# Attention block in raw Bass: where the residual add, the output stores and the residual reloads sit in the eight-step schedule

A Trainium2 kernel in raw Bass, reviewed for correctness before it was run.

## The reference

~~~python
import numpy as np
import jax
import jax.numpy as jnp
def _softmax(x, axis=-1):
    return jax.nn.softmax(x, axis=axis)
def _gelu(x):
    return jax.nn.gelu(x, approximate=True)
def _silu(x):
    return jax.nn.silu(x)
def _sigmoid(x):
    return jax.nn.sigmoid(x)
def _layernorm(x, axis=-1, eps=1e-5):
    m = jnp.mean(x, axis=axis, keepdims=True)
    v = jnp.var(x, axis=axis, keepdims=True)
    return (x - m) / jnp.sqrt(v + eps)
def _scatter_add(tgt, idx, src, axis=0):
    return tgt.at[idx].add(src)
def _segment_sum(src, seg, n):
    return jax.ops.segment_sum(src, seg, n)
kernel_name = 'mk_conv_seq_d1_conv_nchw256_124839'
def setup_inputs(seed: int = 0):
    np.random.seed(seed)
    _w = jnp.asarray
    def _rec_inputs():
        import jax
        import jax.numpy as jnp
        _gk = jax.random.key(seed)
        x = 7.22e-05 + 1 * jax.random.normal(jax.random.fold_in(_gk, 1), (32, 256, 32, 32), jnp.float32)
        return x
    x = _rec_inputs()
    def _L0_conv_setup():
        import jax, jax.numpy as jnp
        import numpy as np
        EPS = 1e-05
        GROUPS = 8
        def group_norm(x, w, b):
            B, C, H, W = x.shape
            xg = x.reshape(B, GROUPS, C // GROUPS, H, W)
            mu = xg.mean(axis=(2, 3, 4), keepdims=True)
            var = xg.var(axis=(2, 3, 4), keepdims=True)
            xn = ((xg - mu) * jax.lax.rsqrt(var + EPS)).reshape(B, C, H, W)
            return xn * w[None, :, None, None] + b[None, :, None, None]
        key = jax.random.key(seed)
        ks = jax.random.split(key, 6)
        B, C, H, W = (32, 256, 32, 32)
        x = jax.random.normal(ks[0], (B, C, H, W), dtype=jnp.float32)
        norm_w = jnp.ones((C,), dtype=jnp.float32)
        norm_b = jnp.zeros((C,), dtype=jnp.float32)
        qkv_w = jax.random.normal(ks[1], (3 * C, C), dtype=jnp.float32) * C ** (-0.5)
        proj_w = jax.random.normal(ks[2], (C, C), dtype=jnp.float32) * C ** (-0.5)
        proj_b = jnp.zeros((C,), dtype=jnp.float32)
        return {'x': x, 'norm_w': norm_w, 'norm_b': norm_b, 'qkv_w': qkv_w, 'proj_w': proj_w, 'proj_b': proj_b}
    _L0_conv_all = _L0_conv_setup()
    _L0_conv_in = {k: v for k, v in _L0_conv_all.items() if k in ('norm_w', 'norm_b', 'qkv_w', 'proj_w', 'proj_b', )}
    del _L0_conv_all
    return {
        "x": x,
        "L0_conv_norm_w": _L0_conv_in["norm_w"],
        "L0_conv_norm_b": _L0_conv_in["norm_b"],
        "L0_conv_qkv_w": _L0_conv_in["qkv_w"],
        "L0_conv_proj_w": _L0_conv_in["proj_w"],
        "L0_conv_proj_b": _L0_conv_in["proj_b"],
    }
def reference(x, L0_conv_norm_w, L0_conv_norm_b, L0_conv_qkv_w, L0_conv_proj_w, L0_conv_proj_b):
    import jax
    import jax.numpy as jnp
    def _L0_conv_ref(x, norm_w, norm_b, qkv_w, proj_w, proj_b):
        import jax, jax.numpy as jnp
        import numpy as np
        EPS = 1e-05
        GROUPS = 8
        def group_norm(x, w, b):
            B, C, H, W = x.shape
            xg = x.reshape(B, GROUPS, C // GROUPS, H, W)
            mu = xg.mean(axis=(2, 3, 4), keepdims=True)
            var = xg.var(axis=(2, 3, 4), keepdims=True)
            xn = ((xg - mu) * jax.lax.rsqrt(var + EPS)).reshape(B, C, H, W)
            return xn * w[None, :, None, None] + b[None, :, None, None]
        B, C, H, W = x.shape
        N = H * W
        h = group_norm(x, norm_w, norm_b)
        qkv = jnp.einsum('oc,bchw->bohw', qkv_w, h)
        q, k, v = jnp.split(qkv, 3, axis=1)
        q = q.reshape(B, C, N).transpose(0, 2, 1)
        k = k.reshape(B, C, N)
        v = v.reshape(B, C, N).transpose(0, 2, 1)
        attn = jnp.einsum('bnc,bcm->bnm', q, k) * C ** (-0.5)
        attn = jax.nn.softmax(attn, axis=-1)
        out = jnp.einsum('bnm,bmc->bnc', attn, v)
        out = out.transpose(0, 2, 1).reshape(B, C, H, W)
        proj = jnp.einsum('oc,bchw->bohw', proj_w, out) + proj_b[None, :, None, None]
        return x + proj
    def _gn(v, G=32, eps=1e-5):
        B_, C_, H_, W_ = v.shape
        g = v.reshape(B_, G, C_ // G, H_, W_)
        m = jnp.mean(g, axis=(2, 3, 4), keepdims=True)
        s = jnp.var(g, axis=(2, 3, 4), keepdims=True)
        return ((g - m) / jnp.sqrt(s + eps)).reshape(v.shape)
    def _ln_c(v, eps=1e-6):
        m = jnp.mean(v, axis=1, keepdims=True)
        s = jnp.var(v, axis=1, keepdims=True)
        return (v - m) / jnp.sqrt(s + eps)
    def _ln_t(v, eps=1e-5):
        m = jnp.mean(v, axis=-1, keepdims=True)
        s = jnp.var(v, axis=-1, keepdims=True)
        return (v - m) / jnp.sqrt(s + eps)
    def _to_tokens(v):
        B_, C_, H_, W_ = v.shape
        return v.reshape(B_, C_, H_ * W_).transpose(0, 2, 1)
    def _from_tokens(t, like):
        B_, C_, H_, W_ = like.shape
        return t.transpose(0, 2, 1).reshape(B_, C_, H_, W_)
    x = _L0_conv_ref(x, L0_conv_norm_w, L0_conv_norm_b, L0_conv_qkv_w, L0_conv_proj_w, L0_conv_proj_b)
    return x
_drawn_inputs = setup_inputs
def setup_inputs(seed=0):
    import zlib
    import numpy as np
    out = dict(_drawn_inputs(seed))
    spreads = {'L0_conv_norm_w': (1.0, 0.2), 'L0_conv_norm_b': (0.0, 0.1), 'L0_conv_proj_b': (0.0, 0.1)}
    factors = {}
    for name, (base, spread) in spreads.items():
        noise = np.random.default_rng([zlib.crc32(name.encode()), seed]).standard_normal(out[name].shape)
        drawn = base * np.exp(spread * noise) if base else spread * noise
        out[name] = jnp.asarray(drawn.astype(out[name].dtype))
    for name, factor in factors.items():
        out[name] = (out[name] * factor).astype(out[name].dtype)
    return out
~~~

## The kernel before

This version deadlocked:

~~~text
DeadlockException: Deadlock detected!
simulate(): machine quiescent with 43 timeline(s) still parked — deadlock:
  core 0 I-1729: parked on DeviceAcquire { device: Engine { engine: PE, component: WAIT_STAGE }, role: OTHER, parts: DeviceParts { mask: 65535, mode: 0 } }
  core 0 I-1729: parked on SemWait { wait: SyncWait { sync_type: semaphore, id: 139, ant_name: Some("exp_done"), wait_mode: sem_ge_imm, wait_value: Some(6), wait_reg: None }, receive_overhead_ns: 29 }
  core 0 I-1730: parked on DeviceAcquire { device: Engine { engine: PE, component: WAIT_STAGE }, role: OTHER, parts: DeviceParts { mask: 65535, mode: 0 } }
  core 0 I-1731: parked on DeviceAcquire { device: Engine { engine: PE, component: WAIT_STAGE }, role: OTHER, parts: DeviceParts { mask: 65535, mode: 0 } }
  core 0 I-1732: parked on DeviceAcquire { device: Engine { engine: PE, component: WAIT_STAGE }, role: OTHER, parts: DeviceParts { mask: 65535, mode: 0 } }
  core 0 I-1733: parked on DeviceAcquire { device: Engine { engine: PE, component: WAIT_STAGE }, role: OTHER, parts: DeviceParts { mask: 65535, mode: 0 } }
  core 0 I-1734: parked on DeviceAcquire { device: Engine { engine: PE, component: WAIT_STAGE }, role: OTHER, parts: DeviceParts { mask: 65535, mode: 0 } }
  core 0 I-1735: parked on DeviceAcquire { device: Engine { engine: PE, component: WAIT_STAGE }, role: OTHER, parts: DeviceParts { mask: 65535, mode: 0 } }
[cut]
~~~

~~~python
from contextlib import ExitStack
import concourse.bass as bass
from concourse import mybir
ALU = mybir.AluOpType
ACT = mybir.ActivationFunctionType
AX_X = mybir.AxisListType.X
F32 = mybir.dt.float32
F32R = mybir.dt.float32r
P = 128
GROUPS = 8
EPS = 1e-5
DMA_INC = 16
BANK = 512
STEPS = 8
PV_LAG = 5
def positive(count):
    return not isinstance(count, int) or count > 0
def within(value, end):
    return not isinstance(value, int) or 0 <= value < end
def attention_block(nc, x, norm_w, norm_b, qkv_w, proj_w, proj_b, out):
    B, C, N = x.shape
    CT = C // P
    KB = N // P
    HALVES = N // BANK
    QB = BANK // P
    SCALE = float(C) ** -0.5
    GROUP = C // GROUPS
    OT = 3 * C // P
    LAST = B * STEPS
    assert KB == STEPS and HALVES == 2 and CT == 2 and P % GROUP == 0 and B % 2 == 0
    x_v = x.rearrange("b (t p) n -> b p t n", p=P)
    x_half = x.rearrange("b (t p) (h n) -> b h p t n", p=P, h=HALVES)
    out_half = out.rearrange("b (t p) (h n) -> b h p t n", p=P, h=HALVES)
    with ExitStack() as ctx:
        def sb(name, shape, dt=F32):
            return ctx.enter_context(nc.sbuf_tensor(name, shape, dt))
        def ps(name, shape):
            return ctx.enter_context(nc.psum_tensor(name, shape, F32))
        def sem(name):
            return ctx.enter_context(nc.semaphore(name))
        qkv_rows = sb("qkv_rows", [P, OT, C])
        proj_rows = sb("proj_rows", [P, CT, C])
        projT = sb("projT", [P, CT, C])
        mixw_hi = sb("mixw_hi", [P, CT, C], F32R)
        mixw_lo = sb("mixw_lo", [P, CT, C], F32R)
        valw_hi = sb("valw_hi", [P, CT, C], F32R)
        valw_lo = sb("valw_lo", [P, CT, C], F32R)
        gain_w = sb("gain_w", [P, CT])
        gain_b = sb("gain_b", [P, CT])
        out_b = sb("out_b", [P, CT])
        ident = sb("ident", [P, P])
        group_mean = sb("group_mean", [P, P])
        minus_half = sb("minus_half", [P, CT])
        x_sb = sb("x_sb", [P, 2, CT, N])
        bn = sb("bn", [P, CT, HALVES, 6])
        chan = sb("chan", [P, CT, 2])
        mu = sb("mu", [P, 2, CT])
        dev = sb("dev", [P, CT])
        dev2 = sb("dev2", [P, CT])
        spread = sb("spread", [P, CT])
        var_eps = sb("var_eps", [P, CT])
        rstd = sb("rstd", [P, CT])
        gain = sb("gain", [P, CT])
        h_hi = sb("h_hi", [P, 2, CT, N], F32R)
        h_lo = sb("h_lo", [P, 2, CT, N], F32R)
        mix_hi = sb("mix_hi", [P, CT, N], F32R)
        mix_lo = sb("mix_lo", [P, CT, N], F32R)
        val_hi = sb("val_hi", [P, KB, C], F32R)
        val_lo = sb("val_lo", [P, KB, C], F32R)
        neg_max = sb("neg_max", [P, 2])
        row_sum = sb("row_sum", [P, 2])
        row_inv = sb("row_inv", [P, 2])
        probs = sb("probs", [P, 2, N])
        pT_hi = sb("pT_hi", [P, HALVES, KB, BANK], F32R)
        pT_lo = sb("pT_lo", [P, HALVES, KB, BANK], F32R)
        y = sb("y", [P, HALVES, CT, BANK])
        ps_scores = ps("ps_scores", [P, N])
        ps_turn = ps("ps_turn", [P, KB, P])
        ps_task = ps("ps_task", [P, 2, BANK])
        ps_out = ps("ps_out", [P, CT, BANK])
        qkv_loaded = sem("qkv_loaded")
        proj_loaded = sem("proj_loaded")
        vectors_loaded = sem("vectors_loaded")
        x_loaded = [sem("x_loaded_even"), sem("x_loaded_odd")]
        again_loaded = [sem("again_loaded_0"), sem("again_loaded_1")]
        stored = [sem("stored_0"), sem("stored_1")]
        zeroed = sem("zeroed")
        ident_ready = sem("ident_ready")
        half_ready = sem("half_ready")
        mean_zeroed = sem("mean_zeroed")
        const_ready = sem("const_ready")
        projT_done = sem("projT_done")
        projT_ready = sem("projT_ready")
        mixw_done = sem("mixw_done")
        valw_done = sem("valw_done")
        fold_hi = sem("fold_hi")
        fold_lo = sem("fold_lo")
        bn_ready = sem("bn_ready")
        chan_ready = sem("chan_ready")
        mean_done = sem("mean_done")
        dev_ready = sem("dev_ready")
        dev2_ready = sem("dev2_ready")
        spread_ready = sem("spread_ready")
        var_done = sem("var_done")
        var_ready = sem("var_ready")
        rstd_ready = sem("rstd_ready")
        gain_ready = sem("gain_ready")
        centred = sem("centred")
        h_hi_ready = sem("h_hi_ready")
        h_full = sem("h_full")
        h_ready = sem("h_ready")
        task_done = sem("task_done")
        task_hi = sem("task_hi")
        task_lo = sem("task_lo")
        scores_done = sem("scores_done")
        max_ready = sem("max_ready")
        exp_done = sem("exp_done")
        inv_ready = sem("inv_ready")
        probs_ready = sem("probs_ready")
        turn_done = sem("turn_done")
        pT_hi_ready = sem("pT_hi_ready")
        pT_lo_ready = sem("pT_lo_ready")
        pv_done = sem("pv_done")
        y_ready = sem("y_ready")
        def tasks(g):
            return g + 3
        def task_target(i, mix, val):
            if i < 2 or i >= 6:
                half = 1 if i < 2 else 0
                return mix[:, i % 2, half * BANK:(half + 1) * BANK]
            return val[:, 2 * (i - 2):2 * (i - 2) + 2]
        def turned(pT, blk):
            return pT[:, blk // QB, :, (blk % QB) * P:(blk % QB + 1) * P]
        def held(eng, count):
            if not isinstance(count, int):
                eng.compute_val(count)
            return count
        def over_images(eng, image, tail):
            for b in range(2):
                image(b, b, 0, 0)
            with eng.Fori(1, B // 2 - 1) as pair:
                first = eng.snap(pair * (2 * STEPS))
                for odd in range(2):
                    image(pair * 2 + odd, odd, first + odd * STEPS, pair)
            for b in range(B - 2, B):
                image(b, b % 2, b * STEPS, b // 2)
            tail(B, 0, B * STEPS, B // 2)
        block = ctx.enter_context(nc.Block())
        @block.sync
        def _(sp):
            def load_x(b, odd):
                sp.dma_start(x_sb[:, odd], x_v[b]).then_inc(x_loaded[odd], DMA_INC)
            load_x(0, 0)
            sp.dma_start(qkv_rows[:], qkv_w.rearrange("(t p) c -> p t c", p=P)).then_inc(qkv_loaded, DMA_INC)
            sp.dma_start(proj_rows[:], proj_w.rearrange("(t p) c -> p t c", p=P)).then_inc(proj_loaded, DMA_INC)
            for tile, vector in ((gain_w, norm_w), (gain_b, norm_b), (out_b, proj_b)):
                sp.dma_start(tile[:], vector.rearrange("(t p) -> p t", p=P),
                             allow_slow_non_contiguous=True).then_inc(vectors_loaded, DMA_INC)
            load_x(1, 1)
            def load_again(b, half):
                if positive(b):
                    sp.wait_ge(stored[half], DMA_INC * b)
                sp.dma_start(y[:, half], x_half[b, half]).then_inc(again_loaded[half], DMA_INC)
            def store(b, half):
                sp.wait_ge(y_ready, CT * (HALVES * b + half + 1))
                sp.dma_start(out_half[b, half], y[:, half]).then_inc(stored[half], DMA_INC)
            def image(b, odd, g, pair):
                if within(b + 2, B):
                    sp.wait_ge(h_ready, CT * (b + 1))
                    load_x(b + 2, odd)
                load_again(b, 0)
                if positive(b):
                    store(b - 1, 1)
                load_again(b, 1)
                store(b, 0)
            def tail(b, odd, g, pair):
                store(b - 1, 1)
            over_images(sp, image, tail)
            for half in range(HALVES):
                sp.wait_ge(stored[half], DMA_INC * B)
        @block.gpsimd
        def _(pool):
            nc.gpsimd.memset(ident[:], 0.0).then_inc(zeroed, 1)
            pool.wait_ge(zeroed, 1)
            nc.gpsimd.affine_select(out=ident[:], in_=ident[:], compare_op=ALU.not_equal, fill=1.0, base=0,
                                    pattern=[[-1, P]], channel_multiplier=1).then_inc(ident_ready, 1)
            def normalise(c, odd, steps):
                pool.wait_ge(vectors_loaded, 3 * DMA_INC)
                pool.wait_ge(var_ready, c + 1)
                nc.gpsimd.tensor_tensor(rstd[:], var_eps[:], minus_half[:], ALU.pow).then_inc(rstd_ready, 1)
                pool.wait_ge(rstd_ready, c + 1)
                nc.gpsimd.tensor_tensor(gain[:], rstd[:], gain_w[:], ALU.mult).then_inc(gain_ready, 1)
                pool.wait_ge(vectors_loaded, 3 * DMA_INC)
                pool.wait_ge(gain_ready, c + 1)
                for t in range(CT):
                    nc.gpsimd.tensor_scalar(x_sb[:, odd, t], x_sb[:, odd, t], mu[:, odd, t:t + 1],
                                            gain[:, t:t + 1], ALU.subtract, ALU.mult).then_inc(centred, 1)
                all_centred = held(pool, CT * (c + 1))
                scores_before = held(pool, steps - STEPS)
                pool.wait_ge(vectors_loaded, 3 * DMA_INC)
                if positive(scores_before):
                    pool.wait_ge(scores_done, scores_before)
                pool.wait_ge(centred, all_centred)
                for t in range(CT):
                    nc.gpsimd.tensor_scalar(h_hi[:, odd, t], x_sb[:, odd, t], gain_b[:, t:t + 1], None,
                                            ALU.add).then_inc(h_hi_ready, 1)
                pool.wait_ge(vectors_loaded, 3 * DMA_INC)
                pool.wait_ge(h_hi_ready, CT * (c + 1))
                for t in range(CT):
                    nc.gpsimd.tensor_scalar(x_sb[:, odd, t], x_sb[:, odd, t], gain_b[:, t:t + 1], None,
                                            ALU.add).then_inc(h_full, 1)
                for t in range(CT):
                    pool.wait_ge(h_full, CT * c + t + 1)
                    nc.gpsimd.tensor_tensor(h_lo[:, odd, t], x_sb[:, odd, t], h_hi[:, odd, t].bitcast(F32),
                                            ALU.subtract).then_inc(h_ready, 1)
            pool.wait_ge(half_ready, 1)
            normalise(0, 0, 0)
            def image(b, odd, g, pair):
                if within(b + 1, B):
                    normalise(b + 1, 1 - odd, g + STEPS)
            over_images(pool, image, lambda *_: None)
        @block.scalar
        def _(act):
            act.wait_ge(projT_done, 1)
            nc.scalar.copy(projT[:], ps_scores[:, 0:CT * C]).then_inc(projT_ready, 1)
            act.wait_ge(mixw_done, 1)
            nc.scalar.mul(mixw_hi[:], ps_turn[:, 0:4], SCALE).then_inc(fold_hi, 1)
            act.wait_ge(valw_done, 1)
            nc.scalar.copy(valw_hi[:], ps_turn[:, 4:8]).then_inc(fold_hi, 1)
            def task_high(b, i, g):
                act.wait_ge(task_done, tasks(g))
                nc.scalar.copy(task_target(i, mix_hi, val_hi), ps_task[:, i % 2]).then_inc(task_hi, 1)
            task_high(-1, 6, -2)
            task_high(-1, 7, -1)
            def step(b, i, g):
                if within(g - 1, LAST):
                    act.wait_ge(turn_done, g)
                    blk = (i - 1) % STEPS
                    nc.scalar.copy(turned(pT_hi, blk), ps_turn[:]).then_inc(pT_hi_ready, 1)
                if within(g, LAST):
                    act.wait_ge(max_ready, g + 1)
                    nc.scalar.activation(probs[:, i % 2], ps_scores[:], ACT.Exp, bias=neg_max[:, i % 2:i % 2 + 1],
                                         accum_out=row_sum[:, i % 2:i % 2 + 1]).then_inc(exp_done, 1)
                if within(g + 2, LAST):
                    task_high(b, i, g)
            def image(b, odd, g, pair):
                for i in range(STEPS):
                    step(b, i, g + i)
            over_images(act, image, lambda b, odd, g, pair: step(b, 0, g))
        @block.vector
        def _(dve):
            nc.vector.memset(minus_half[:], -0.5).then_inc(half_ready, 1)
            nc.vector.memset(group_mean[:], 0.0).then_inc(mean_zeroed, 1)
            dve.wait_ge(mean_zeroed, 1)
            for k in range(P // GROUP):
                members = slice(k * GROUP, (k + 1) * GROUP)
                nc.vector.memset(group_mean[members, members], 1.0 / GROUP).then_inc(const_ready, 1)
            dve.wait_ge(fold_hi, 1)
            nc.vector.scalar_tensor_tensor(mixw_lo[:], ps_turn[:, 0:4], SCALE, mixw_hi[:].bitcast(F32),
                                           ALU.mult, ALU.subtract).then_inc(fold_lo, 1)
            dve.wait_ge(fold_hi, 2)
            nc.vector.tensor_tensor(valw_lo[:], ps_turn[:, 4:8], valw_hi[:].bitcast(F32),
                                    ALU.subtract).then_inc(fold_lo, 1)
            def channel_stats(c, odd, pair, t):
                if t == 0:
                    dve.wait_ge(x_loaded[odd], DMA_INC * (pair + 1))
                for k in range(HALVES):
                    nc.vector.bn_stats(bn[:, t, k], x_sb[:, odd, t, k * BANK:(k + 1) * BANK]).then_inc(bn_ready, 1)
                before = held(dve, c)
                all_stats = held(dve, HALVES * (CT * c + t + 1))
                dve.wait_ge(x_loaded[0], DMA_INC)
                if t == 0 and positive(c):
                    dve.wait_ge(spread_ready, before)
                dve.wait_ge(bn_ready, all_stats)
                nc.vector.bn_aggr(chan[:, t], bn[:, t]).then_inc(chan_ready, 1)
            def group_stats(c, odd, ps_mean):
                dve.wait_ge(mean_done, c + 1)
                nc.vector.tensor_tensor(dev[:], chan[:, :, 0], ps_mean, ALU.subtract).then_inc(dev_ready, 1)
                if positive(c - 1):
                    dve.wait_ge(centred, CT * (c - 1))
                nc.vector.tensor_copy(mu[:, odd], ps_mean).then_inc(dev_ready, 1)
                dve.wait_ge(dev_ready, 2 * (c + 1))
                nc.vector.tensor_tensor(dev2[:], dev[:], dev[:], ALU.mult).then_inc(dev2_ready, 1)
                dve.wait_ge(dev2_ready, c + 1)
                nc.vector.tensor_tensor(spread[:], dev2[:], chan[:, :, 1], ALU.add).then_inc(spread_ready, 1)
            def group_var(c, ps_var):
                dve.wait_ge(var_done, c + 1)
                if positive(c):
                    dve.wait_ge(rstd_ready, c)
                nc.vector.tensor_scalar(var_eps[:], ps_var, EPS, None, ALU.add).then_inc(var_ready, 1)
            def task_low(b, i, g):
                dve.wait_ge(task_hi, tasks(g))
                nc.vector.tensor_tensor(task_target(i, mix_lo, val_lo), ps_task[:, i % 2],
                                        task_target(i, mix_hi, val_hi).bitcast(F32), ALU.subtract).then_inc(task_lo, 1)
            for t in range(CT):
                channel_stats(0, 0, 0, t)
            group_stats(0, 0, ps_out[:, 0, 0:CT])
            group_var(0, ps_out[:, 1, 0:CT])
            for t in range(CT):
                channel_stats(1, 1, 0, t)
            task_low(-1, 6, -2)
            task_low(-1, 7, -1)
            group_stats(1, 1, ps_task[:, 0, 0:CT])
            def residual(b, half):
                dve.wait_ge(pv_done, HALVES * b + half + 1)
                dve.wait_ge(again_loaded[half], DMA_INC * (b + 1))
                for t in range(CT):
                    nc.vector.scalar_tensor_tensor(y[:, half, t], ps_out[:, t], out_b[:, t:t + 1], y[:, half, t],
                                                   ALU.add, ALU.add).then_inc(y_ready, 1)
            def step(b, i, g, odd, pair):
                s = i % 2
                if within(g, LAST):
                    dve.wait_ge(scores_done, g + 1)
                    nc.vector.tensor_reduce(neg_max[:, s:s + 1], ps_scores[:], AX_X, ALU.max,
                                            negate=True).then_inc(max_ready, 1)
                if within(g - 1, LAST):
                    blk = (i - 1) % STEPS
                    dve.wait_ge(pT_hi_ready, g)
                    nc.vector.tensor_tensor(turned(pT_lo, blk), ps_turn[:], turned(pT_hi, blk).bitcast(F32),
                                            ALU.subtract).then_inc(pT_lo_ready, 1)
                if within(g, LAST):
                    dve.wait_ge(exp_done, g + 1)
                    nc.vector.reciprocal(row_inv[:, s:s + 1], row_sum[:, s:s + 1]).then_inc(inv_ready, 1)
                    dve.wait_ge(inv_ready, g + 1)
                    nc.vector.tensor_scalar(probs[:, s], probs[:, s], row_inv[:, s:s + 1], None,
                                            ALU.mult).then_inc(probs_ready, 1)
                if within(g + 2, LAST):
                    task_low(b, i, g)
                if i == 0 and within(b + 1, B):
                    group_var(b + 1, ps_task[:, 1, 0:CT])
                if i == 0 and positive(b):
                    residual(b - 1, 1)
                if i == 4 and within(b, B):
                    residual(b, 0)
                if i in (5, 6) and within(b + 2, B):
                    channel_stats(b + 2, odd, pair + 1, i - 5)
                if i == 7 and within(b + 2, B):
                    group_stats(b + 2, odd, ps_task[:, 0, 0:CT])
            def image(b, odd, g, pair):
                for i in range(STEPS):
                    step(b, i, g + i, odd, pair)
            over_images(dve, image, lambda b, odd, g, pair: step(b, 0, g, odd, pair))
        @block.tensor
        def _(pe):
            def split_product(dst, weights, moving, start, stop):
                (w_hi, w_lo), (m_hi, m_lo) = weights, moving
                nc.tensor.matmul(dst, w_hi, m_hi, start=start, stop=False)
                nc.tensor.matmul(dst, w_hi, m_lo, start=False, stop=False)
                return nc.tensor.matmul(dst, w_lo, m_hi, start=False, stop=stop)
            pe.wait_ge(ident_ready, 1)
            pe.wait_ge(proj_loaded, DMA_INC)
            for k in range(CT):
                for t in range(CT):
                    at = k * C + t * P
                    last = nc.tensor.transpose(ps_scores[:, at:at + P], proj_rows[:, t, k * P:(k + 1) * P], ident[:])
            last.then_inc(projT_done, 1)
            pe.wait_ge(qkv_loaded, DMA_INC)
            for c in range(CT):
                for t in range(CT):
                    last = nc.tensor.matmul(ps_turn[:, 2 * c:2 * c + 2], qkv_rows[:, t, c * P:(c + 1) * P],
                                            qkv_rows[:, CT + t], start=(t == 0), stop=(t == CT - 1))
            last.then_inc(mixw_done, 1)
            pe.wait_ge(projT_ready, 1)
            for c in range(CT):
                for t in range(CT):
                    last = nc.tensor.matmul(ps_turn[:, 4 + 2 * c:6 + 2 * c], qkv_rows[:, 2 * CT + t, c * P:(c + 1) * P],
                                            projT[:, t], start=(t == 0), stop=(t == CT - 1))
            last.then_inc(valw_done, 1)
            def mean_over_groups(c, dst):
                pe.wait_ge(chan_ready, CT * (c + 1))
                nc.tensor.matmul(dst, group_mean[:], chan[:, :, 0], start=True, stop=True).then_inc(mean_done, 1)
            def var_over_groups(c, dst):
                pe.wait_ge(spread_ready, c + 1)
                nc.tensor.matmul(dst, group_mean[:], spread[:], start=True, stop=True).then_inc(var_done, 1)
            def task(b, i, g, odd):
                bank = ps_task[:, i % 2]
                if i < 2 or i >= 6:
                    half = 1 if i < 2 else 0
                    cols = slice(half * BANK, (half + 1) * BANK)
                    for k in range(CT):
                        chans = slice((i % 2) * P, (i % 2 + 1) * P)
                        last = split_product(bank, (mixw_hi[:, k, chans], mixw_lo[:, k, chans]),
                                             (h_hi[:, odd, k, cols], h_lo[:, odd, k, cols]), k == 0, k == CT - 1)
                else:
                    for m in range(2):
                        keys = slice((2 * (i - 2) + m) * P, (2 * (i - 2) + m + 1) * P)
                        for k in range(CT):
                            last = split_product(bank[:, m * C:(m + 1) * C],
                                                 (h_hi[:, odd, k, keys], h_lo[:, odd, k, keys]),
                                                 (valw_hi[:, k], valw_lo[:, k]), k == 0, k == CT - 1)
                last.then_inc(task_done, 1)
            pe.wait_ge(const_ready, P // GROUP)
            mean_over_groups(0, ps_out[:, 0, 0:CT])
            var_over_groups(0, ps_out[:, 1, 0:CT])
            pe.wait_ge(fold_lo, 2)
            pe.wait_ge(h_ready, CT)
            task(-1, 6, -2, 0)
            task(-1, 7, -1, 0)
            pe.wait_ge(task_lo, 1)
            mean_over_groups(1, ps_task[:, 0, 0:CT])
            def step(b, i, g, odd):
                if within(g, LAST):
                    if i == 0:
                        pe.wait_ge(task_lo, tasks(g - 1))
                    if i == 4:
                        pe.wait_ge(task_lo, tasks(g - 3))
                    if positive(g):
                        pe.wait_ge(exp_done, g)
                    q = slice(i * P, (i + 1) * P)
                    for half in range(HALVES):
                        cols = slice(half * BANK, (half + 1) * BANK)
                        for k in range(CT):
                            last = split_product(ps_scores[:, cols], (mix_hi[:, k, q], mix_lo[:, k, q]),
                                                 (h_hi[:, odd, k, cols], h_lo[:, odd, k, cols]), k == 0, k == CT - 1)
                    last.then_inc(scores_done, 1)
                if within(g - 1, LAST):
                    pe.wait_ge(probs_ready, g)
                    if positive(g - 1):
                        pe.wait_ge(pT_lo_ready, g - 1)
                    for m in range(KB):
                        last = nc.tensor.transpose(ps_turn[:, m], probs[:, (i - 1) % 2, m * P:(m + 1) * P], ident[:])
                    last.then_inc(turn_done, 1)
                if i == 0 and within(b + 1, B):
                    pe.wait_ge(task_lo, tasks(g - 1))
                    var_over_groups(b + 1, ps_task[:, 1, 0:CT])
                if i == 7 and within(b + 2, B):
                    pe.wait_ge(task_lo, tasks(g - 1))
                    mean_over_groups(b + 2, ps_task[:, 0, 0:CT])
                if within(g + 2, LAST):
                    pe.wait_ge(task_lo, tasks(g - 2))
                    if i == 0 and within(b + 1, B):
                        pe.wait_ge(dev_ready, 2 * (b + 2))
                    if i == 1 and within(b + 1, B):
                        pe.wait_ge(var_ready, b + 2)
                    if i == 6:
                        pe.wait_ge(h_ready, CT * (b + 2))
                    task(b, i, g, 1 - odd if i >= 6 else odd)
                products(b, i, g)
            def products(b, i, g):
                if not within(g - PV_LAG, LAST):
                    return
                quarter = (i - PV_LAG) % QB
                half = 1 if PV_LAG - QB <= i < PV_LAG else 0
                if quarter == 0:
                    pe.wait_ge(pT_lo_ready, g - 1)
                    done = CT * (HALVES * b + (half if half == 0 else -1))
                    if positive(done):
                        pe.wait_ge(y_ready, done)
                if half == 0:
                    pe.wait_ge(task_lo, tasks(g - 3))
                for m in range(2 * quarter, 2 * quarter + 2):
                    for t in range(CT):
                        chans = slice(t * P, (t + 1) * P)
                        last = split_product(ps_out[:, t], (val_hi[:, m, chans], val_lo[:, m, chans]),
                                             (pT_hi[:, half, m], pT_lo[:, half, m]), m == 0, m == KB - 1)
                if quarter == QB - 1:
                    last.then_inc(pv_done, 1)
            def image(b, odd, g, pair):
                for i in range(STEPS):
                    step(b, i, g + i, odd)
            def tail(b, odd, g, pair):
                for i in range(PV_LAG):
                    step(b, i, g + i, odd)
            over_images(pe, image, tail)
_INS = ["x", "L0_conv_norm_w", "L0_conv_norm_b", "L0_conv_qkv_w", "L0_conv_proj_w", "L0_conv_proj_b"]
def kernel(**inputs):
    import numpy as _np
    import concourse.bacc as _bacc
    from concourse import mybir as _mybir
    from concourse.bass_utils import run_bass_kernel_spmd as _run
    nc = _bacc.Bacc("TRN2", target_bir_lowering=False, num_devices=1)
    arrays, args = {}, []
    shape = inputs["x"].shape
    for name in _INS:
        a = _np.ascontiguousarray(inputs[name])
        if name == "x":
            a = a.reshape(shape[0], shape[1], shape[2] * shape[3])
        arrays[f"in_{name}_dram"] = a
        args.append(nc.dram_tensor(f"in_{name}_dram", a.shape, _mybir.dt.from_np(a.dtype), kind="ExternalInput").ap())
    flat = (shape[0], shape[1], shape[2] * shape[3])
    args.append(nc.dram_tensor("out_dram", flat, _mybir.dt.float32, kind="ExternalOutput").ap())
    attention_block(nc, *args)
    r = _run(nc, [arrays], core_ids=[0])
    return r.results[0]["out_dram"].reshape(shape)
~~~

## The change

The kernel runs group norm, attention and projection for 32 images as a software pipeline of eight query-block steps per image, with the value product trailing the scores by `PV_LAG = 5` steps. The change moves the Vector engine's residual adds to the steps where each half of the value product finishes: half 0 at step 0 and half 1 at step 4 of the following image. The sync engine then stores half by half for the previous image and reloads the same half of `y` for the current one. The Vector tail is lengthened so the last image drains.

~~~diff
--- before.py
+++ after.py
@@ -167,15 +167,15 @@
             def image(b, odd, g, pair):
                 if within(b + 2, B):
                     sp.wait_ge(h_ready, CT * (b + 1))
                     load_x(b + 2, odd)
-                load_again(b, 0)
-                if positive(b):
-                    store(b - 1, 1)
-                load_again(b, 1)
-                store(b, 0)
+                for half in range(HALVES):
+                    if positive(b):
+                        store(b - 1, half)
+                    load_again(b, half)
             def tail(b, odd, g, pair):
-                store(b - 1, 1)
+                for half in range(HALVES):
+                    store(b - 1, half)
             over_images(sp, image, tail)
             for half in range(HALVES):
                 sp.wait_ge(stored[half], DMA_INC * B)
         @block.gpsimd
@@ -327,20 +327,21 @@
                 if within(g + 2, LAST):
                     task_low(b, i, g)
                 if i == 0 and within(b + 1, B):
                     group_var(b + 1, ps_task[:, 1, 0:CT])
-                if i == 0 and positive(b):
-                    residual(b - 1, 1)
-                if i == 4 and within(b, B):
-                    residual(b, 0)
+                if i in (0, 4) and positive(b):
+                    residual(b - 1, i // 4)
                 if i in (5, 6) and within(b + 2, B):
                     channel_stats(b + 2, odd, pair + 1, i - 5)
                 if i == 7 and within(b + 2, B):
                     group_stats(b + 2, odd, ps_task[:, 0, 0:CT])
             def image(b, odd, g, pair):
                 for i in range(STEPS):
                     step(b, i, g + i, odd, pair)
-            over_images(dve, image, lambda b, odd, g, pair: step(b, 0, g, odd, pair))
+            def tail(b, odd, g, pair):
+                for i in range(PV_LAG):
+                    step(b, i, g + i, odd, pair)
+            over_images(dve, image, tail)
         @block.tensor
         def _(pe):
             def split_product(dst, weights, moving, start, stop):
                 (w_hi, w_lo), (m_hi, m_lo) = weights, moving
~~~

## The check

The check is the build for the chip, then a run in the instruction-level simulator with its race detector on. The run must end, and the outputs must be finite and agree with the reference within bounds. The ways it can end:

A. it passes
B. a data race: two accesses to the same memory (SBUF, PSUM or DRAM) that nothing orders, a PSUM bank conflict among them
C. a semaphore race: a wait that different increments can meet, or an increment or clear that is not ordered with a wait and can change what the wait sees
D. deadlock or hang: instructions wait on each other for ever, whether the build finds the cycle, the simulator stops, or the run times out
E. NaN or inf turns up in an output or on the way
F. wrong values: finite, but they differ from the reference by more than the check allows
G. a read of memory that was never written or still holds another tile's data, or an access out of bounds
H. the build refuses the kernel: no space, an operand or instruction that the hardware rules do not allow, or a check of the builder such as low-precision accumulation
I. the chip stops the program with an error

## The review, before the run

**Cause of the old deadlock.** In `products`, half 0 runs at i = 5, 6, 7 and at i = 0 of the next image. Half 1 runs at i = 1 to 4 of the next image. `pv_done` therefore reaches 2b+1 at step 0 of image b+1 and 2b+2 at step 4 of image b+1. The old `residual(b, 0)` at i = 4 of image 0 waited for `pv_done` 1, which PE gives at g = 8. PE stood at g = 6 on `exp_done` 6, as the tool message shows.

**New placement.** `residual(b - 1, i // 4)` waits for 2b-1 at i = 0 and 2b at i = 4. PE signals both within that same step. Nothing earlier in that PE step needs the Vector work that follows the residual.

**`ps_out` reuse.**
- At i = 1 PE waits for `y_ready` 4b-2, which is residual (b-1, 0), added by Vector at step 0.
- At i = 5 it waits for 4b, which is residual (b-1, 1), added at step 4.
- Both come from an earlier Vector step, so there is no cycle.

**`y` and its semaphores.**
- `store(b - 1, half)` waits for `CT * (HALVES * b + half + 1)` evaluated at b-1, matching the order of the adds.
- `load_again(b, half)` waits for `stored[half]` 16b, exactly the store just issued.
- The Trainium skill's DMA page warns about two DMAs in flight on one semaphore. Here each `stored[half]` and `again_loaded[half]` has one at a time.
- Image 0 issues only loads, and the tail issues both stores of image 31. Each half gets 32 stores, so the final wait for `DMA_INC * B` is met.

**Sync order.** `load_x(b + 2)` follows `store(b - 2, 1)` and `load_again(b - 1, 1)`, which need Vector step 4 of image b-1. Vector needs that x only at step 5 of image b. This is safe.

**Tail.** Vector runs i = 0 to 4 with b = 32, giving the last `pT_lo` and both residuals. `y_ready` ends at 128. PE waits for at most 126 there, `pT_lo_ready` 256 and `task_lo` `tasks(253)` = 256, all reached.

**`val`, single-buffered, the tightest reuse.**
- Tasks at i = 2..5 overwrite key blocks (0,1), (2,3), (4,5), (6,7). Half 1 of the old image reads those pairs at i = 1..4, one step earlier in PE order. The Scalar write waits for the later `task_done`.
- Half 0 reads each pair after `tasks(g - 3)`, which is that pair's own task.

**`pT`.** Half 0 is last read at i = 0 and rewritten at i = 1 after that step's `turn_done`. Half 1 is last read at i = 4 and rewritten at i = 5. Quarter 0 waits for `pT_lo_ready` g-1, which covers the fourth block.

**`ps_task`.** The mean in bank 0 is protected by `dev_ready` 2(b+2), and the variance in bank 1 by `var_ready` b+2. Tasks wait for `task_lo` two steps back. The PSUM page says a starting matmul clears bits over its whole bank; no other accumulation group is open in that bank then. `ps_out` keeps its two banks to itself between quarters.

**Statistics and h.** `chan` waits for `spread_ready`, `mu` for `centred`, `var_eps` for `rstd_ready`. The h slot waits for all eight scores of the image that last used it. `out_b` has no direct Vector wait, but `vectors_loaded` reaches Vector through Pool, PE and `pv_done`.

**Numerics.** The folded query-key and value-projection weights have the right orientation. The maximum is subtracted before Exp, and each split product drops only the low-by-low term. No read precedes its first write.

**Loop.** Pairs 1 to 14 cover images 2 to 29. The `within` and `positive` guards hold for all of them.

The least trusted place is the register-valued waits inside `Fori`. The earlier run stopped in image 0 and never exercised them, nor any residual or store. The arithmetic closes on every trip traced.

Chances: A 82%, B 5%, C 3%, D 5%, E 0.5%, F 2.5%, G 1%, H 0.7%, I 0.3%.

Forecast: A

## The result

The version failed with a data race.

~~~text
PsumBankConflict: PSUM bank conflict (core 0): PE WRITE(ps_scores) and the earlier DVE READ(ps_scores) both use PSUM bank 0, partitions 0-31, and nothing orders them: the earlier instruction is DVE instruction #73 and engine PE is only synchronized with DVE instructions through #72. Two engines may not access one 2048-byte PSUM bank within the same 32-partition quadrant at the same time, reads included and whether or not their bytes overlap (here partitions 0-127 on DVE and 0-127 on PE): the bank is one single-ported RAM per partition and the hardware does not arbitrate. On trn2 the NEFF runs to completion and NRT reports TRAINIUM_NC_ERROR_TYPE_PSUM_COLLISION (NRT_EXEC_COMPLETED_WITH_ERR, code 1004), a colliding read can return corrupted data and a colliding Activation or DVE write is mostly dropped; measured for every pairing of a PE write, an Activation read or write and a DVE read or write in one block, clean across quadrants and across banks. Order the two with a semaphore wait, or put them on different banks. (neuron-cc's scheduler fences such pairs, in a pass concourse does not run; Tile serializes the accesses to each PSUM bank.)
Prior Instruction I-841 : DVE TensorReduce wait:S[scores_done]>=8 out=[dt.float32@neg_max_set+1:[[2, 128], [1, 1]]] in=[dt.float32@ps_scores_set:[[1024, 128], [1, 1024]]] op=AluOpType.max axis=AxisListType.X negate=True  update:S[max_ready]++1
Current Instruction I-1819 :  PE Matmult wait:S[task_lo]>=2 out=[dt.float32@ps_scores_set:[[1024, 128], [1, 512]]] in=[dt.float32r@h_hi_set+2048:[[4096, 128], [1, 512]], dt.float32r@mix_hi_set:[[2048, 128], [1, 128]]] start_tensor_calc=True stop_tensor_calc=False tile_size=(128, 128) tile_position=(0, 0) 
~~~

## The repair

A later version passed the same check. Against the failing version:

~~~diff
--- before.py
+++ after.py
@@ -137,7 +137,7 @@
             return count
         def over_images(eng, image, tail):
             for b in range(2):
-                image(b, b, 0, 0)
+                image(b, b, b * STEPS, 0)
             with eng.Fori(1, B // 2 - 1) as pair:
                 first = eng.snap(pair * (2 * STEPS))
                 for odd in range(2):
~~~

## Why

The fault is in the shared loop driver, in a line the change did not touch: `image(b, b, 0, 0)` under `for b in range(2):`. The third argument is the global step number `g`. Images 2 to 29 get `first + odd * STEPS` and the last images get `b * STEPS`, but image 1 gets 0 instead of 8. Image 1 therefore reuses image 0's target in every wait counted from `g`.

The failing matmul is the first score product of image 1. Its moving operand `h_hi_set+2048` is slot `odd` = 1, since one slot holds CT * N = 2048 elements. Its wait `task_lo>=2` is `tasks(g - 1)` with g = 0. With g = 8 the target would be `tasks(7)` = 10, which Vector posts after the step-7 reduce.

The ordering of `ps_scores` rests on `if positive(g): pe.wait_ge(exp_done, g)`. At g = 0 that wait is not emitted. At g = 8 it would wait for the Exp of step 7. Exp waits for `max_ready` 8, which the step-7 reduce posts, so PE would follow both readers of `ps_scores`.

The earlier instruction fits. It waits for `scores_done>=8` and writes `neg_max` column 1, which is the Vector reduce of step 7 in image 0.

Counting Vector instructions from the code, without waits, gives the numbers in the message:
- Setup, from the first memset through `group_stats(1, ...)`, has 31.
- Step 0 has 5 and steps 1 to 4 have 5 each, giving 56.
- Steps 5 and 6 have 8 each, giving 72.

Number 72 is the second `bn_aggr` of `channel_stats(2, ...)`, and number 73 is the reduce. PE knows of 72 through `mean_over_groups(2, ...)` at step 7, which waits for `chan_ready` 6. Its later waits before the conflicting matmul name only older Vector work. The reduce and the matmul are therefore unordered on bank 0.

The same zero does more damage, by reading and not run. At image 1, step 0, `within(g - 1, LAST)` is false, so block 7 of image 0 is never transposed. `products` returns for i = 0 to 4, so the rest of image 0's value product is skipped.

The version before had the same line. Its Vector engine stopped at step 4 of image 0 in `residual(0, 0)`. PE, further on at g = 6, then waited for `exp_done` 6. It stopped before image 1, so the deadlock hid this fault.

The repair is one line, `image(b, b, b * STEPS, 0)`. It leaves image 0 at 0 and gives image 1 g = 8, which brings back the `exp_done` 8 wait, the missing transpose and the skipped products. This cures the cause: it restores both the work and the order instead of adding a wait to satisfy the checker. No line of the repair is unrelated.

Because nothing else differs in the version that passed, the moved residual adds, stores and reloads were sound. Had the conflict not stopped it, the failing version would by reading have hung (not run): in image 1 Vector waits in `residual(0, 0)` for `pv_done` 1, which PE has not posted, and PE at step 5 waits for `y_ready` 4, which only the residual adds post.

## On a chip

It would do harm on a chip. The Trainium skill's PSUM page says such an overlap is not arbitrated, ends with status 1004 and can return wrong data to the reader; whether the two really overlap in time is not shown. Apart from timing, the code as printed skips the transpose of block 7 and part of the value product of image 0, and by reading then hangs in image 1, so a correct result could not be expected (not run).

## The review in hindsight

The step that went wrong is "Pairs 1 to 14 cover images 2 to 29. The `within` and `positive` guards hold for all of them." It checked the `Fori` trips and left out the two images before them. The rest assumed g = b * STEPS everywhere, as in "which PE gives at g = 8". For image 1 no g = 8 exists in the code printed.

Substituting b = 1 into `image(b, b, 0, 0)` would have shown it: `positive(g)` is false, so PE's `exp_done` wait disappears. `ps_scores` was also missing from the buffers reviewed. At steps 1 to 7 that wait is its only guard against its readers; at step 0 the `task_lo` wait, also too low here, is a second.

At least two statements were false for these trips. "PE signals both within that same step" fails at step 0 of image 1, where `products` returns. "The h slot waits for all eight scores of the image that last used it" fails for image 2, where `scores_before` is 0 and that wait is dropped.

The least-trusted place was put at the register-valued waits, but the fault was in plain integers. The analysis of the moved residual adds and stores was right for g = b * STEPS, as the one-line repair confirms.

## What to carry to other kernels

When one driver feeds a counter to a prologue, a loop and an epilogue, evaluate that counter at every trip of each, and check that it runs on without a repeat or a gap. A guard such as `if positive(g)` drops the wait entirely when the counter is wrongly zero, so a repeated zero removes ordering silently. After a deadlock is cured, code that the earlier run never reached is untested, and its unchanged lines need the same trace as the changed ones. For every PSUM bank, name the wait that puts the next writer behind all earlier readers.
